# A change to a kernel

A Trainium2 kernel in raw Bass. Each change is traced through the code before it is run; then its result is given, and at the end why.

## The kernel

This version passes the check below.

~~~python
import concourse.bass as bass
from concourse import mybir
from contextlib import ExitStack
B = 512
D = 128
N_TABLES = 26
F = N_TABLES + 1
P = 128
TILES = B // P
SLOTS = 32
COLS = 28
PAIR_COLS = (F + 1) // 2
CHUNKS = (PAIR_COLS + 3) // 4
H1, H2 = 512, 256
PART = 125
ONEHOT = [5, 9, 21, 22, 2, 3, 4]
GATHERED = [f for f in range(N_TABLES) if f not in ONEHOT]
FEATURE_OF_SLOT = [0] + [f + 1 for f in ONEHOT] + [f + 1 for f in GATHERED]
SLOT_ONEHOT = 1
SLOT_GATHERED = 1 + len(ONEHOT)
GROUP = 4
GROUPS = [list(range(g, min(g + GROUP, len(GATHERED)))) for g in range(0, len(GATHERED), GROUP)]
BIAS_ROW = 64
ON_DVE = []
ROWS_AFTER = [[(0, 1), (1, 3), (3, 5), (5, 5)], [(0, 1), (1, 2), (2, 3), (3, 5)], [(0, 1), (1, 1), (1, 2), (2, 3)]]
RING = 5
MADE_FIRST = 4
RING_ACT = 4
def by_act(rows, c):
    return c == rows - 1 or rows > 8 and c == rows // 2
LAST = TILES - 1
BATCH = 32
BATCHES = [(t, s) for t in range(TILES) for s in range(0, P, BATCH)]
PARTS_POOL = [(0, 64), (64, 96)]
PIECES = [(t, 0, H1) for t in range(LAST)] + [(LAST, 0, H1 // 2), (LAST, H1 // 2, H1)]
def order():
    n, groups = len(ONEHOT), len(GROUPS)
    def rows(t, first, end=groups):
        return [x for g in range(first, min(end, groups)) for x in (("rows", t, g), ("out", "rows", t, g))]
    steps = [("make", 0, 0), ("split", 0), ("make", 0, 1), ("out", "dense")]
    for i in range(n):
        steps += [("onehot", i)]
        if i + 1 < n:
            steps += [("split", i + 1), ("make", i + 1, 0), ("make", i + 1, 1)]
        else:
            steps += [("weights", 0)]
        steps += [("out", "onehot", i)]
        if i >= 1:
            steps += rows(0, i - 1, i)
    steps += rows(0, n - 1)
    def pairs(b):
        return [("gram", b), ("pairs", b)]
    for t in range(LAST):
        for q in range(4):
            steps += pairs(4 * t + q)
            if t == 0:
                steps += [*rows(t + 1, *ROWS_AFTER[t][q]), ("weights", q + 1)]
            elif q == 0:
                steps += rows(t + 1, *ROWS_AFTER[t][q])
            elif q == 1:
                steps += [("one", t - 1), *rows(t + 1, *ROWS_AFTER[t][q])]
            elif q == 2:
                steps += [("hidden", t - 1), ("out", "hidden", t - 1), *rows(t + 1, *ROWS_AFTER[t][q])]
            else:
                steps += [("bias", t - 1), ("two", t - 1), *rows(t + 1, *ROWS_AFTER[t][q])]
        steps += [("parts", t)]
    t, b = LAST - 1, 4 * LAST
    return steps + [*rows(LAST, 3, 4), ("one", t), *rows(LAST, 4), ("hidden", t), ("out", "hidden", t),
                    *pairs(b), *pairs(b + 1), *pairs(b + 2), *pairs(b + 3), ("parts", LAST), ("bias", t), ("two", t),
                    ("one", LAST), ("one", LAST + 1), ("hidden", LAST), ("out", "hidden", LAST), ("bias", LAST),
                    ("hidden", LAST + 1), ("out", "hidden", LAST + 1), ("two", LAST)]
def tower(nc, dense, ids, ids_by_table, tables, w1_pairs, w1_dense, b1, w2, b2, w3, identity, row_ids,
          pair_mask, out):
    fp32, f32r, i32 = mybir.dt.float32, mybir.dt.float32r, mybir.dt.int32
    ALU, ACT = mybir.AluOpType, mybir.ActivationFunctionType
    n_onehot = len(ONEHOT)
    rows_per_part = [tables[f].shape[0] // PART for f in ONEHOT]
    max_rows = max(rows_per_part)
    with ExitStack() as ctx:
        def sb(name, shape, dt=fp32):
            return ctx.enter_context(nc.sbuf_tensor(name, shape, dt))
        def sem(name):
            return ctx.enter_context(nc.semaphore(name))
        index = sb("index", [P, TILES, N_TABLES], i32)
        onehot_ids = [sb(f"onehot_ids{i}", [P, B], i32) for i in range(3)]
        ident = sb("ident", [P, P])
        row_id = sb("row_id", [P, 4, max_rows])
        mask = sb("mask", [P, CHUNKS], i32)
        dense_rows = sb("dense_rows", [P, TILES, D])
        rows = sb("rows", [P, 2, len(GATHERED), D])
        XT = sb("XT", [P, TILES, P, SLOTS])
        tables_raw = sb("tables_raw", [P, 2 * max_rows * D])
        table = [tables_raw[:, i * max_rows * D:(i + 1) * max_rows * D].rearrange("p (r d) -> p r d", d=D)
                 for i in range(2)]
        table_hi = [sb(f"table_hi{i}", [P, max_rows, D], f32r) for i in range(2)]
        table_lo = [sb(f"table_lo{i}", [P, max_rows, D], f32r) for i in range(2)]
        onehot_dve = [sb(f"onehot_dve{i}", [P, B], f32r) for i in range(RING)]
        onehot_act = [sb(f"onehot_act{i}", [P, B], f32r) for i in range(RING_ACT)]
        distance = sb("distance", [P, B])
        Z = sb("Z", [P, CHUNKS, 2, P])
        w1_raw = tables_raw[:, 0:CHUNKS * H1].rearrange("p (c n) -> p c n", n=H1)
        w1d = sb("w1d", [P, 2, H1])
        w2s = sb("w2s", [P, H1 // P, H2])
        Zp = [sb(f"Z_{x}", [P, 2, CHUNKS, P], f32r) for x in "hl"]
        denseT = [sb(f"denseT_{x}", [P, TILES, P], f32r) for x in "hl"]
        w1p = [sb(f"w1p_{x}", [P, CHUNKS, H1], f32r) for x in "hl"]
        w1s = [sb(f"w1s_{x}", [P, H1], f32r) for x in "hl"]
        ones = sb("ones", [1, P])
        h1 = sb("h1", [P, 2, H1])
        h1T = sb("h1T", [P, H1 // P, P])
        b2s = sb("b2s", [1, H2])
        w3s = sb("w3s", [P, H2])
        h2w = sb("h2w", [P, H2])
        y = sb("y", [P, TILES])
        gram = ctx.enter_context(nc.psum_tensor("gram", [P, 4, 512], fp32))
        featT = ctx.enter_context(nc.psum_tensor("featT", [P, 2, 512], fp32))
        ps1 = [ctx.enter_context(nc.psum_tensor("ps1", [P, H1], fp32))[:, :]] * LAST
        ps1 += [gram[:, half, 0:H1 // 2] for half in range(2)]
        ps2 = ctx.enter_context(nc.psum_tensor("ps2", [P, 512], fp32))[:, 0:H2]
        index_loaded = sem("index_loaded")
        row_id_loaded = sem("row_id_loaded")
        ident_loaded = sem("ident_loaded")
        mask_loaded = sem("mask_loaded")
        ids_loaded = [sem(f"ids_loaded{i}") for i in range(3)]
        dense_loaded = sem("dense_loaded")
        w1d_loaded = sem("w1d_loaded")
        w1_loaded = sem("w1_loaded")
        w2_loaded = sem("w2_loaded")
        table_loaded = [sem(f"table_loaded{i}") for i in range(2)]
        gathered = [[sem(f"gathered{t}_{g}") for g in range(len(GROUPS))] for t in range(TILES)]
        padded = sem("padded")
        w1_summed = sem("w1_summed")
        weights_hi = sem("weights_hi")
        weights_lo = sem("weights_lo")
        bias_row = sem("bias_row")
        hi_ready = sem("hi_ready")
        lo_ready = sem("lo_ready")
        onehot_ready = sem("onehot_ready")
        distance_ready = sem("distance_ready")
        onehot_ready_act = sem("onehot_ready_act")
        onehot_used = sem("onehot_used")
        featT_ready = sem("featT_ready")
        featT_act = sem("featT_act")
        featT_dve = sem("featT_dve")
        dense_hi = sem("dense_hi")
        dense_lo = sem("dense_lo")
        gram_ready = sem("gram_ready")
        base_copied = sem("base_copied")
        pairs_done = sem("pairs_done")
        Zhi_ready = sem("Zhi_ready")
        Zlo_ready = sem("Zlo_ready")
        Zhi_pool = sem("Zhi_pool")
        Zlo_pool = sem("Zlo_pool")
        ps1_ready = sem("ps1_ready")
        h1_ready = sem("h1_ready")
        ps2_ready = sem("ps2_ready")
        h2_ready = sem("h2_ready")
        ones_ready = sem("ones_ready")
        y_ready = sem("y_ready")
        stored = sem("stored")
        banks = [("dense",)] + [s for s in order() if s[0] in ("rows", "hidden")]
        act_banks = [s[1:] for s in order() if s[0] == "out" and s[1:] not in ON_DVE]
        dve_banks = [s[1:] for s in order() if s[0] == "out" and s[1:] in ON_DVE]
        blocks = [(i, c) for i in range(n_onehot) for c in range(rows_per_part[i])]
        dve_blocks = [b for b in blocks if not by_act(rows_per_part[b[0]], b[1])]
        act_blocks = [b for b in blocks if by_act(rows_per_part[b[0]], b[1])]
        def written(bank):
            if bank[0] == "onehot":
                return onehot_used, sum(rows_per_part[:bank[1] + 1])
            return featT_ready, banks.index(bank) + 1
        def copied_out(bank):
            if bank in act_banks:
                return featT_act, act_banks.index(bank) + 1
            return featT_dve, dve_banks.index(bank) + 1
        def bank_to_XT(bank):
            if bank[0] == "onehot":
                src = gram[:, bank[1] % 4, :]
                return XT[:, :, :, SLOT_ONEHOT + bank[1]], src.rearrange("d (p t) -> d t p", t=TILES)
            src = featT[:, banks.index(bank) % 2, :]
            if bank[0] == "dense":
                return XT[:, :, :, 0], src.rearrange("d (t p) -> d t p", t=TILES)
            _, t, g = bank
            k = len(GROUPS[g])
            s = SLOT_GATHERED + GROUPS[g][0]
            return (XT[:, t, :, s:s + k].rearrange("d p s -> d s p"),
                    src[:, 0:k * P].rearrange("d (s p) -> d s p", s=k))
        def pair_block(batch, i, j, first, count):
            t, s0 = BATCHES[batch]
            bank = 2 * (batch % 2)
            src = gram[32 * i:32 * i + 32, bank:bank + 2, 0:4 * 4 * COLS]
            at = COLS * i + first
            src = src.rearrange("p b (q c) -> p b q c", q=4)[:, :, :, at:at + 4 * (count - 1) + 1:4]
            dst = Z[32 * j:32 * j + 32, 0:count, t % 2, s0:s0 + BATCH]
            dst = dst.rearrange("p k (b q i) -> p b q k i", b=2, q=4)[:, :, :, :, i]
            return dst, src
        def pairs_of(t):
            return 16 * sum(b[0] <= t for b in BATCHES)
        tail = slice(0, BIAS_ROW + 1)
        weights = [((w1_summed, 1), w1s[0][:, :], w1s[1][:, :], w1d[:, 0, :])]
        weights += [((w1_loaded, 16 * 3), w1p[0][:, c, :], w1p[1][:, c, :], w1_raw[:, c, :])
                    for c in range(CHUNKS - 1)]
        weights += [((w1_loaded, 16 * 3), w1p[0][tail, CHUNKS - 1, :], w1p[1][tail, CHUNKS - 1, :],
                     w1_raw[tail, CHUNKS - 1, :])]
        block = ctx.enter_context(nc.Block())
        @block.sync
        def _(sp):
            def load_table(i):
                r = rows_per_part[i]
                if i >= 3:
                    sp.wait_ge(onehot_ready, sum(b[0] <= i - 3 for b in dve_blocks))
                    sp.wait_ge(onehot_ready_act, sum(b[0] <= i - 3 for b in act_blocks))
                sp.dma_start(onehot_ids[i % 3][0:PART, :],
                             ids_by_table[i:i + 1, :].to_broadcast([PART, B])).then_inc(ids_loaded[i % 3], 16)
                if i >= 2:
                    sp.wait_ge(hi_ready, i - 1)
                    sp.wait_ge(lo_ready, i - 1)
                sp.dma_start(table[i % 2][0:PART, 0:r, :],
                             tables[ONEHOT[i]].rearrange("(p r) d -> p r d", r=r)).then_inc(table_loaded[i % 2], 16)
            sp.dma_start(index[:, :, :], ids.rearrange("(p t) f -> p t f", t=TILES)).then_inc(index_loaded, 16)
            sp.dma_start(row_id[:, :, :], row_ids).then_inc(row_id_loaded, 16)
            load_table(0)
            sp.dma_start(ident[:, :], identity).then_inc(ident_loaded, 16)
            sp.dma_start(dense_rows[:, :, :], dense.rearrange("(p t) d -> p t d", t=TILES)).then_inc(dense_loaded, 16)
            load_table(1)
            sp.dma_start(mask[:, :], pair_mask).then_inc(mask_loaded, 16)
            load_table(2)
            sp.dma_start(w1d[:, :, :], w1_dense.rearrange("(c p) n -> p c n", c=2)).then_inc(w1d_loaded, 16)
            sp.dma_start(w2s[:, :, :], w2.rearrange("(c p) n -> p c n", p=P)).then_inc(w2_loaded, 16)
            sp.dma_start(b2s[:, :], b2.unsqueeze(0)).then_inc(w2_loaded, 16)
            sp.dma_start(w3s[:, :], w3.rearrange("n o -> o n").to_broadcast([P, H2])).then_inc(w2_loaded, 16)
            for i in range(3, n_onehot):
                load_table(i)
            sp.wait_ge(hi_ready, n_onehot)
            sp.wait_ge(lo_ready, n_onehot)
            sp.dma_start(w1_raw[:, 0:CHUNKS - 1, :], w1_pairs[:, 0:CHUNKS - 1, :]).then_inc(w1_loaded, 16)
            sp.dma_start(w1_raw[0:BIAS_ROW, CHUNKS - 1, :], w1_pairs[0:BIAS_ROW, CHUNKS - 1, :]).then_inc(w1_loaded, 16)
            sp.dma_start(w1_raw[BIAS_ROW:BIAS_ROW + 1, CHUNKS - 1, :], b1.unsqueeze(0)).then_inc(w1_loaded, 16)
            sp.wait_ge(y_ready, TILES)
            sp.dma_start(out.rearrange("(p t) n -> p (t n)", t=TILES), y[:, :]).then_inc(stored, 16)
            sp.wait_ge(stored, 16)
        @block.gpsimd
        def _(pool):
            pool.wait_ge(index_loaded, 16)
            for t in range(TILES):
                for g, group in enumerate(GROUPS):
                    if t >= 2:
                        pool.wait_ge(*written(("rows", t - 2, g)))
                    for k in group:
                        f = GATHERED[k]
                        pool.indirect_dma_start(
                            rows[:, t % 2, k, :], None, tables[f],
                            bass.IndirectOffsetOnAxis(ap=index[:, t, f:f + 1], axis=0),
                        ).then_inc(gathered[t][g], 16)
            pool.wait_ge(ps1_ready, LAST - 1)
            for n, (first, end) in enumerate(PARTS_POOL):
                pool.wait_ge(pairs_done, 16 * (4 * LAST + end // BATCH))
                whole = Z[:, :, LAST % 2, first:end]
                high = Zp[0][:, LAST % 2, :, first:end]
                nc.gpsimd.tensor_copy(high, whole).then_inc(Zhi_pool, 1)
                pool.wait_ge(Zhi_pool, n + 1)
                nc.gpsimd.tensor_tensor(Zp[1][:, LAST % 2, :, first:end], whole, high.bitcast(fp32),
                                        ALU.subtract).then_inc(Zlo_pool, 1)
        @block.scalar
        def _(act):
            def copy(dst, src):
                return nc.scalar.activation(dst, src, ACT.Copy)
            for step, *a in order():
                if step == "split":
                    i, = a
                    r = rows_per_part[i]
                    act.wait_ge(table_loaded[i % 2], 16 * (i // 2 + 1))
                    if i >= 2:
                        act.wait_ge(*written(("onehot", i - 2)))
                    copy(table_hi[i % 2][0:PART, 0:r, :], table[i % 2][0:PART, 0:r, :]).then_inc(hi_ready, 1)
                elif step == "make" and a[1] == 1:
                    i = a[0]
                    act.wait_ge(row_id_loaded, 16)
                    act.wait_ge(ids_loaded[i % 3], 16 * (i // 3 + 1))
                    for n, (_, c) in enumerate(act_blocks):
                        if act_blocks[n][0] != i:
                            continue
                        if n:
                            act.wait_ge(onehot_ready_act, n)
                        nc.scalar.activation(distance[0:PART, :], onehot_ids[i % 3][0:PART, :], ACT.Abs,
                                             bias=row_id[0:PART, 2 + int(rows_per_part[i] == max_rows), c:c + 1],
                                             ).then_inc(distance_ready, 1)
                        act.wait_ge(distance_ready, n + 1)
                        if n >= RING_ACT:
                            act.wait_ge(onehot_used, blocks.index(act_blocks[n - RING_ACT]) + 1)
                        nc.scalar.activation(onehot_act[n % RING_ACT][0:PART, :], distance[0:PART, :], ACT.Relu,
                                             bias=1.0, scale=-1.0).then_inc(onehot_ready_act, 1)
                elif step == "out" and a[0] == "hidden":
                    bank = tuple(a)
                    t, first, end = PIECES[a[1]]
                    act.wait_ge(*written(bank))
                    if t >= 1:
                        act.wait_ge(ps2_ready, t)
                    src = featT[:, banks.index(bank) % 2, 0:end - first].rearrange("n (c p) -> n c p", p=P)
                    copy(h1T[:, first // P:end // P, :], src).then_inc(featT_act, 1)
                elif step == "out" and tuple(a) in act_banks:
                    act.wait_ge(*written(tuple(a)))
                    dst, src = bank_to_XT(tuple(a))
                    if a[0] == "dense":
                        copy(denseT[0][:, :, :], src).then_inc(dense_hi, 1)
                    copy(dst, src).then_inc(featT_act, 1)
                elif step == "weights":
                    piece, = a
                    act.wait_ge(*weights[piece][0])
                    _, high, _, raw = weights[piece]
                    copy(high, raw).then_inc(weights_hi, 1)
                elif step == "pairs":
                    batch, = a
                    t = BATCHES[batch][0]
                    if t >= 2:
                        act.wait_ge(Zlo_ready, 2 * (t - 1))
                    act.wait_ge(gram_ready, batch + 1)
                    for i in range(4):
                        for j in range(4):
                            count = len(range(j, PAIR_COLS, 4))
                            dst, src = pair_block(batch, i, j, PAIR_COLS - 1 + j, count)
                            copy(dst, src).then_inc(base_copied, 1)
                elif step == "one":
                    piece, = a
                    t, first, end = PIECES[piece]
                    act.wait_ge(ps1_ready, piece + 1)
                    if t >= 2:
                        act.wait_ge(*written(("hidden", t - 2)))
                    nc.scalar.activation(h1[:, t % 2, first:end], ps1[piece], ACT.Relu).then_inc(h1_ready, 1)
        @block.vector
        def _(dve):
            def low(dst, whole, high):
                return nc.vector.tensor_tensor(dst, whole, high.bitcast(fp32), ALU.subtract)
            nc.vector.memset(XT[:, :, :, F:SLOTS], 0.0).then_inc(padded, 1)
            nc.vector.memset(Z[BIAS_ROW:P, CHUNKS - 1, :, :], 1.0).then_inc(bias_row, 1)
            nc.vector.memset(ones[:, :], 1.0).then_inc(ones_ready, 1)
            dve.wait_ge(row_id_loaded, 16)
            for step, *a in order():
                if step == "split":
                    i, = a
                    r = rows_per_part[i]
                    dve.wait_ge(hi_ready, i + 1)
                    if i >= 2:
                        dve.wait_ge(*written(("onehot", i - 2)))
                    low(table_lo[i % 2][0:PART, 0:r, :], table[i % 2][0:PART, 0:r, :],
                        table_hi[i % 2][0:PART, 0:r, :]).then_inc(lo_ready, 1)
                elif step == "make":
                    i, rest = a
                    r = rows_per_part[i]
                    dve.wait_ge(ids_loaded[i % 3], 16 * (i // 3 + 1))
                    for n, (_, c) in enumerate(dve_blocks):
                        if dve_blocks[n][0] != i or (c >= min(MADE_FIRST, r)) != rest:
                            continue
                        if n >= RING:
                            dve.wait_ge(onehot_used, blocks.index(dve_blocks[n - RING]) + 1)
                        nc.vector.tensor_scalar(onehot_dve[n % RING][0:PART, :], onehot_ids[i % 3][0:PART, :],
                                                row_id[0:PART, int(r == max_rows), c:c + 1], None,
                                                ALU.is_equal).then_inc(onehot_ready, 1)
                elif step == "out" and a[0] == "dense":
                    dve.wait_ge(dense_hi, 1)
                    dve.wait_ge(featT_act, 1)
                    low(denseT[1][:, :, :], featT[:, 0, :].rearrange("d (t p) -> d t p", t=TILES),
                        denseT[0][:, :, :]).then_inc(dense_lo, 1)
                elif step == "out" and tuple(a) in dve_banks:
                    dve.wait_ge(*written(tuple(a)))
                    nc.vector.tensor_copy(*bank_to_XT(tuple(a))).then_inc(featT_dve, 1)
                elif step == "weights":
                    piece, = a
                    if piece == 0:
                        dve.wait_ge(w1d_loaded, 16)
                        nc.vector.tensor_tensor(w1d[:, 0, :], w1d[:, 0, :], w1d[:, 1, :],
                                                ALU.add).then_inc(w1_summed, 1)
                    dve.wait_ge(weights_hi, piece + 1)
                    _, high, lo, raw = weights[piece]
                    low(lo, raw, high).then_inc(weights_lo, 1)
                elif step == "pairs":
                    batch, = a
                    if batch == 0:
                        dve.wait_ge(mask_loaded, 16)
                    for i in range(4):
                        dve.wait_ge(base_copied, 16 * batch + 4 * (i + 1))
                        for j in range(4):
                            count = len(range(j, PAIR_COLS - 1, 4))
                            dst, src = pair_block(batch, i, j, j, count)
                            m = mask[32 * j:32 * j + 32, 0:count].unsqueeze(1).unsqueeze(1)
                            nc.vector.copy_predicated(dst, m.to_broadcast([32, 2, 4, count]),
                                                      src).then_inc(pairs_done, 1)
                elif step == "parts":
                    t, = a
                    if t == 0:
                        dve.wait_ge(bias_row, 1)
                    dve.wait_ge(pairs_done, pairs_of(t))
                    if t >= 2:
                        dve.wait_ge(ps1_ready, t - 1)
                    pieces = [(slice(0, 2), slice(0, P)), (slice(2, CHUNKS), slice(0, P))]
                    if t == LAST:
                        pieces = [(slice(0, CHUNKS), slice(P - BATCH, P))]
                    for n, (c, samples) in enumerate(pieces):
                        whole = Z[:, c, t % 2, samples]
                        high = Zp[0][:, t % 2, c, samples]
                        nc.vector.tensor_copy(high, whole).then_inc(Zhi_ready, 1)
                        dve.wait_ge(Zhi_ready, 2 * t + n + 1)
                        low(Zp[1][:, t % 2, c, samples], whole, high).then_inc(Zlo_ready, 1)
                elif step == "two":
                    t, = a
                    dve.wait_ge(ps2_ready, t + 1)
                    if t >= 1:
                        dve.wait_ge(y_ready, t)
                    nc.vector.scalar_tensor_tensor(h2w[:, :], ps2, 0.0, w3s[:, :], ALU.max,
                                                   ALU.mult).then_inc(h2_ready, 1)
                    dve.wait_ge(h2_ready, t + 1)
                    nc.vector.reduce_sum(y[:, t:t + 1], h2w[:, :], mybir.AxisListType.X).then_inc(y_ready, 1)
        @block.tensor
        def _(pe):
            def bank_free(bank):
                n = banks.index(bank)
                if n >= 2:
                    pe.wait_ge(*copied_out(banks[n - 2]))
                if n == 2:
                    pe.wait_ge(dense_lo, 1)
            def product(dst, x, w, first, last):
                for n, (i, j) in enumerate(((0, 0), (0, 1), (1, 0))):
                    mm = nc.tensor.matmul(dst, x[i], w[j], start=first and n == 0, stop=last and n == 2)
                return mm
            pe.wait_ge(ident_loaded, 16)
            pe.wait_ge(dense_loaded, 16)
            for t in range(TILES):
                last = nc.tensor.transpose(featT[:, 0, t * P:(t + 1) * P], dense_rows[:, t, :], ident[:, :])
            last.then_inc(featT_ready, 1)
            for step, *a in order():
                if step == "onehot":
                    i, = a
                    if i >= 4:
                        pe.wait_ge(*copied_out(("onehot", i - 4)))
                    pe.wait_ge(hi_ready, i + 1)
                    pe.wait_ge(lo_ready, i + 1)
                    r = rows_per_part[i]
                    for c in range(r):
                        if by_act(r, c):
                            m = act_blocks.index((i, c))
                            pe.wait_ge(onehot_ready_act, m + 1)
                            x = onehot_act[m % RING_ACT]
                        else:
                            m = dve_blocks.index((i, c))
                            pe.wait_ge(onehot_ready, m + 1)
                            x = onehot_dve[m % RING]
                        for part in (table_hi, table_lo):
                            last = nc.tensor.matmul(gram[:, i % 4, :], part[i % 2][0:PART, c, :], x[0:PART, :],
                                                    start=(c == 0 and part is table_hi),
                                                    stop=(c == r - 1 and part is table_lo))
                        last.then_inc(onehot_used, 1)
                elif step == "rows":
                    t, g = a
                    n = banks.index(("rows", t, g))
                    bank_free(("rows", t, g))
                    pe.wait_ge(gathered[t][g], 16 * len(GROUPS[g]))
                    for s, k in enumerate(GROUPS[g]):
                        last = nc.tensor.transpose(featT[:, n % 2, s * P:(s + 1) * P], rows[:, t % 2, k, :],
                                                   ident[:, :])
                    last.then_inc(featT_ready, 1)
                elif step == "gram":
                    batch, = a
                    t, s0 = BATCHES[batch]
                    bank = 2 * (batch % 2)
                    pe.wait_ge(padded, 1)
                    for b in (("onehot", n_onehot - 1), ("rows", t, len(GROUPS) - 2), ("rows", t, len(GROUPS) - 1)):
                        pe.wait_ge(*copied_out(b))
                    if batch >= 2:
                        pe.wait_ge(pairs_done, 16 * (batch - 1))
                    for q in range(BATCH // 4):
                        s = s0 + 4 * q
                        last = nc.tensor.matmul(gram[:, bank + q // 4, q % 4 * 4 * COLS:(q % 4 + 1) * 4 * COLS],
                                                XT[:, t, s:s + 4, :], XT[:, t, s:s + 4, 0:COLS],
                                                start=True, stop=True)
                    last.then_inc(gram_ready, 1)
                elif step == "one":
                    piece, = a
                    t, first, end = PIECES[piece]
                    cols = slice(first, end)
                    if t == 0:
                        pe.wait_ge(weights_lo, len(weights))
                        pe.wait_ge(dense_lo, 1)
                    elif t < LAST:
                        pe.wait_ge(h1_ready, t)
                    else:
                        pe.wait_ge(pairs_done, 16 * (len(BATCHES) - 1))
                    product(ps1[piece], [x[:, t, :] for x in denseT], [w[:, cols] for w in w1s], True, False)
                    for c in range(CHUNKS):
                        if t < LAST:
                            pe.wait_ge(Zlo_ready, 2 * t + c // 2 + 1)
                        elif c == 0:
                            pe.wait_ge(Zlo_ready, 2 * LAST + 1)
                            pe.wait_ge(Zlo_pool, len(PARTS_POOL))
                        k = P if c < CHUNKS - 1 else BIAS_ROW + 1
                        last = product(ps1[piece], [x[0:k, t % 2, c, :] for x in Zp],
                                       [w[0:k, c, cols] for w in w1p], False, c == CHUNKS - 1)
                    last.then_inc(ps1_ready, 1)
                elif step == "hidden":
                    piece, = a
                    t, first, end = PIECES[piece]
                    n = banks.index(("hidden", piece))
                    bank_free(("hidden", piece))
                    pe.wait_ge(h1_ready, piece + 1)
                    for c in range(first, end, P):
                        last = nc.tensor.transpose(featT[:, n % 2, c - first:c - first + P], h1[:, t % 2, c:c + P],
                                                   ident[:, :])
                    last.then_inc(featT_ready, 1)
                elif step == "bias":
                    t, = a
                    if t == 0:
                        pe.wait_ge(ones_ready, 1)
                        pe.wait_ge(w2_loaded, 16 * 3)
                    else:
                        pe.wait_ge(h2_ready, t)
                    nc.tensor.matmul(ps2, ones[:, :], b2s[:, :], start=True, stop=False)
                elif step == "two":
                    t, = a
                    for c in range(H1 // P):
                        for piece, (tile, first, _) in enumerate(PIECES):
                            if tile == t and first == c * P:
                                pe.wait_ge(*copied_out(("hidden", piece)))
                        last = nc.tensor.matmul(ps2, h1T[:, c, :], w2s[:, c, :], start=False,
                                                stop=c == H1 // P - 1)
                    last.then_inc(ps2_ready, 1)
def kernel(**inputs):
    import numpy as np
    import concourse.bacc as bacc
    from concourse.bass_utils import run_bass_kernel_spmd
    w1 = np.asarray(inputs["W_top1"])
    w1_pairs = np.zeros((P, CHUNKS, H1), w1.dtype)
    pair_mask = np.zeros((P, CHUNKS), np.int32)
    for k in range(PAIR_COLS):
        c, j = divmod(k, 4)
        for s in range(F):
            near = k + 1 <= s <= k + 13
            pair_mask[32 * j + s, c] = near and k < PAIR_COLS - 1
            if k == PAIR_COLS - 1:
                partner = F - 1 if s < PAIR_COLS - 1 else None
            else:
                partner = None if s == k else k if near else k + 13
            if partner is not None:
                a, b = sorted((FEATURE_OF_SLOT[s], FEATURE_OF_SLOT[partner]))
                w1_pairs[32 * j + s, c] = w1[D + a * F - a * (a + 1) // 2 + b - a - 1]
    w1_dense = np.concatenate([w1[0:D], w1[-D:]])
    ids = np.asarray(inputs["ids"])
    sizes = [inputs[f"tbl_{f}"].shape[0] // PART for f in ONEHOT]
    row_ids = np.zeros((P, 4, max(sizes)), np.float32)
    for w, r in enumerate((min(sizes), max(sizes))):
        row_ids[:, w, 0:r] = np.arange(P)[:, None] * r + np.arange(r)[None, :]
        row_ids[:, 2 + w, 0:r] = -row_ids[:, w, 0:r]
    nc = bacc.Bacc("TRN2", target_bir_lowering=False, num_devices=1)
    arrays = {}
    def given(name, a):
        arrays[name] = np.ascontiguousarray(a)
        return nc.dram_tensor(name, arrays[name].shape, mybir.dt.from_np(arrays[name].dtype),
                              kind="ExternalInput").ap()
    out = nc.dram_tensor("out_0", (B, 1), mybir.dt.float32, kind="ExternalOutput").ap()
    tower(
        nc,
        given("dense", inputs["r_dense_features"]),
        given("ids", ids),
        given("ids_by_table", ids.T[ONEHOT]),
        [given(f"tbl_{f}", inputs[f"tbl_{f}"]) for f in range(N_TABLES)],
        given("w1_pairs", w1_pairs),
        given("w1_dense", w1_dense),
        given("b1", inputs["b_top1"]),
        given("w2", inputs["W_top2"]),
        given("b2", inputs["b_top2"]),
        given("w3", inputs["W_top3"]),
        given("identity", np.eye(P, dtype=np.float32)),
        given("row_ids", row_ids),
        given("pair_mask", pair_mask),
        out,
    )
    result = run_bass_kernel_spmd(nc, [arrays], core_ids=[0])
    return result.results[0]["out_0"]
~~~

## The check

Each version is built for the chip and then run in the instruction-level simulator with its race detector on. The run must end, and the outputs must be finite and agree with the reference within bounds. A version can fail by a data race, a semaphore race, a deadlock, NaN or inf, wrong values, a read of memory that it has not written, or a refusal by the build. The simulator fills memory that was never written with NaN and refuses most reads of bytes that still belong to an earlier tile.

## Change 1, to the kernel above

~~~diff
--- before.py
+++ after.py
@@ -14,18 +14,24 @@
 H1, H2 = 512, 256
 PART = 125
 ONEHOT = [5, 9, 21, 22, 2, 3, 4]
-GATHERED = [f for f in range(N_TABLES) if f not in ONEHOT]
+PARTLY, PARTLY_FROM = 6, 2
+GATHERED = [f for f in range(N_TABLES) if f not in ONEHOT + [PARTLY]] + [PARTLY]
 FEATURE_OF_SLOT = [0] + [f + 1 for f in ONEHOT] + [f + 1 for f in GATHERED]
 SLOT_ONEHOT = 1
 SLOT_GATHERED = 1 + len(ONEHOT)
 GROUP = 4
 GROUPS = [list(range(g, min(g + GROUP, len(GATHERED)))) for g in range(0, len(GATHERED), GROUP)]
+def group(t, g):
+    return [k for k in GROUPS[g] if t < PARTLY_FROM or GATHERED[k] != PARTLY]
 BIAS_ROW = 64
 ON_DVE = []
 ROWS_AFTER = [[(0, 1), (1, 3), (3, 5), (5, 5)], [(0, 1), (1, 2), (2, 3), (3, 5)], [(0, 1), (1, 1), (1, 2), (2, 3)]]
-RING = 5
-MADE_FIRST = 4
-RING_ACT = 4
+WARM_UP = 12
+N = len(ONEHOT)
+PARTLY_STEPS = [[[], [], [], []], [[("split", N)], [("make", N, 0)], [("make", N, 1), ("onehot", N), ("out", "onehot", N)], []], [[]] * 4]
+RING = 7
+MADE_FIRST = 6
+RING_ACT = 3
 def by_act(rows, c):
     return c == rows - 1 or rows > 8 and c == rows // 2
 LAST = TILES - 1
@@ -37,13 +43,17 @@
     n, groups = len(ONEHOT), len(GROUPS)
     def rows(t, first, end=groups):
         return [x for g in range(first, min(end, groups)) for x in (("rows", t, g), ("out", "rows", t, g))]
-    steps = [("make", 0, 0), ("split", 0), ("make", 0, 1), ("out", "dense")]
+    steps = [("make", 0, 0), ("split", 0), ("make", 0, 1)]
     for i in range(n):
         steps += [("onehot", i)]
+        if i == 0:
+            steps += [("dense",)]
         if i + 1 < n:
             steps += [("split", i + 1), ("make", i + 1, 0), ("make", i + 1, 1)]
         else:
             steps += [("weights", 0)]
+        if i == 0:
+            steps += [("out", "dense")]
         steps += [("out", "onehot", i)]
         if i >= 1:
             steps += rows(0, i - 1, i)
@@ -55,14 +65,18 @@
             steps += pairs(4 * t + q)
             if t == 0:
                 steps += [*rows(t + 1, *ROWS_AFTER[t][q]), ("weights", q + 1)]
+                steps += PARTLY_STEPS[t][q]
             elif q == 0:
-                steps += rows(t + 1, *ROWS_AFTER[t][q])
+                steps += rows(t + 1, *ROWS_AFTER[t][q]) + PARTLY_STEPS[t][q]
             elif q == 1:
                 steps += [("one", t - 1), *rows(t + 1, *ROWS_AFTER[t][q])]
+                steps += PARTLY_STEPS[t][q]
             elif q == 2:
                 steps += [("hidden", t - 1), ("out", "hidden", t - 1), *rows(t + 1, *ROWS_AFTER[t][q])]
+                steps += PARTLY_STEPS[t][q]
             else:
                 steps += [("bias", t - 1), ("two", t - 1), *rows(t + 1, *ROWS_AFTER[t][q])]
+                steps += PARTLY_STEPS[t][q]
         steps += [("parts", t)]
     t, b = LAST - 1, 4 * LAST
     return steps + [*rows(LAST, 3, 4), ("one", t), *rows(LAST, 4), ("hidden", t), ("out", "hidden", t),
@@ -74,7 +88,7 @@
     fp32, f32r, i32 = mybir.dt.float32, mybir.dt.float32r, mybir.dt.int32
     ALU, ACT = mybir.AluOpType, mybir.ActivationFunctionType
     n_onehot = len(ONEHOT)
-    rows_per_part = [tables[f].shape[0] // PART for f in ONEHOT]
+    rows_per_part = [tables[f].shape[0] // PART for f in ONEHOT + [PARTLY]]
     max_rows = max(rows_per_part)
     with ExitStack() as ctx:
         def sb(name, shape, dt=fp32):
@@ -105,7 +119,7 @@
         denseT = [sb(f"denseT_{x}", [P, TILES, P], f32r) for x in "hl"]
         w1p = [sb(f"w1p_{x}", [P, CHUNKS, H1], f32r) for x in "hl"]
         w1s = [sb(f"w1s_{x}", [P, H1], f32r) for x in "hl"]
-        ones = sb("ones", [1, P])
+        ones = sb("ones", [P, P])
         h1 = sb("h1", [P, 2, H1])
         h1T = sb("h1T", [P, H1 // P, P])
         b2s = sb("b2s", [1, H2])
@@ -158,14 +172,23 @@
         ones_ready = sem("ones_ready")
         y_ready = sem("y_ready")
         stored = sem("stored")
-        banks = [("dense",)] + [s for s in order() if s[0] in ("rows", "hidden")]
+        banks = [("dense",)] + [s for s in order() if s[0] in ("rows", "hidden") or s == ("onehot", n_onehot)]
         act_banks = [s[1:] for s in order() if s[0] == "out" and s[1:] not in ON_DVE]
         dve_banks = [s[1:] for s in order() if s[0] == "out" and s[1:] in ON_DVE]
-        blocks = [(i, c) for i in range(n_onehot) for c in range(rows_per_part[i])]
+        blocks = [(i, c) for i in range(n_onehot + 1) for c in range(rows_per_part[i])]
         dve_blocks = [b for b in blocks if not by_act(rows_per_part[b[0]], b[1])]
         act_blocks = [b for b in blocks if by_act(rows_per_part[b[0]], b[1])]
+        def block(ring, i):
+            return ring[0:PART, 0:B if i < n_onehot else (TILES - PARTLY_FROM) * P]
+        def ids_of(i):
+            ids = onehot_ids[i % 3][0:PART, :]
+            if i < n_onehot:
+                return ids
+            return ids.rearrange("c (p t) -> c t p", t=TILES)[:, PARTLY_FROM:TILES, :]
+        def as_ids(block, i):
+            return block if i < n_onehot else block.rearrange("c (t p) -> c t p", p=P)
         def written(bank):
-            if bank[0] == "onehot":
+            if bank[0] == "onehot" and bank[1] < n_onehot:
                 return onehot_used, sum(rows_per_part[:bank[1] + 1])
             return featT_ready, banks.index(bank) + 1
         def copied_out(bank):
@@ -173,6 +196,9 @@
                 return featT_act, act_banks.index(bank) + 1
             return featT_dve, dve_banks.index(bank) + 1
         def bank_to_XT(bank):
+            if bank == ("onehot", n_onehot):
+                src = featT[:, banks.index(bank) % 2, 0:(TILES - PARTLY_FROM) * P]
+                return (XT[:, PARTLY_FROM:TILES, :, F - 1], src.rearrange("d (t p) -> d t p", p=P))
             if bank[0] == "onehot":
                 src = gram[:, bank[1] % 4, :]
                 return XT[:, :, :, SLOT_ONEHOT + bank[1]], src.rearrange("d (p t) -> d t p", t=TILES)
@@ -180,7 +206,7 @@
             if bank[0] == "dense":
                 return XT[:, :, :, 0], src.rearrange("d (t p) -> d t p", t=TILES)
             _, t, g = bank
-            k = len(GROUPS[g])
+            k = len(group(t, g))
             s = SLOT_GATHERED + GROUPS[g][0]
             return (XT[:, t, :, s:s + k].rearrange("d p s -> d s p"),
                     src[:, 0:k * P].rearrange("d (s p) -> d s p", s=k))
@@ -201,51 +227,60 @@
                     for c in range(CHUNKS - 1)]
         weights += [((w1_loaded, 16 * 3), w1p[0][tail, CHUNKS - 1, :], w1p[1][tail, CHUNKS - 1, :],
                      w1_raw[tail, CHUNKS - 1, :])]
-        block = ctx.enter_context(nc.Block())
-        @block.sync
+        program = ctx.enter_context(nc.Block())
+        @program.sync
         def _(sp):
-            def load_table(i):
-                r = rows_per_part[i]
+            def load_ids(i):
                 if i >= 3:
                     sp.wait_ge(onehot_ready, sum(b[0] <= i - 3 for b in dve_blocks))
                     sp.wait_ge(onehot_ready_act, sum(b[0] <= i - 3 for b in act_blocks))
                 sp.dma_start(onehot_ids[i % 3][0:PART, :],
                              ids_by_table[i:i + 1, :].to_broadcast([PART, B])).then_inc(ids_loaded[i % 3], 16)
+            def load_table(i):
+                r = rows_per_part[i]
                 if i >= 2:
                     sp.wait_ge(hi_ready, i - 1)
                     sp.wait_ge(lo_ready, i - 1)
                 sp.dma_start(table[i % 2][0:PART, 0:r, :],
-                             tables[ONEHOT[i]].rearrange("(p r) d -> p r d", r=r)).then_inc(table_loaded[i % 2], 16)
+                             tables[(ONEHOT + [PARTLY])[i]].rearrange("(p r) d -> p r d", r=r)).then_inc(table_loaded[i % 2], 16)
             sp.dma_start(index[:, :, :], ids.rearrange("(p t) f -> p t f", t=TILES)).then_inc(index_loaded, 16)
             sp.dma_start(row_id[:, :, :], row_ids).then_inc(row_id_loaded, 16)
+            load_ids(0)
             load_table(0)
             sp.dma_start(ident[:, :], identity).then_inc(ident_loaded, 16)
             sp.dma_start(dense_rows[:, :, :], dense.rearrange("(p t) d -> p t d", t=TILES)).then_inc(dense_loaded, 16)
+            load_ids(1)
             load_table(1)
             sp.dma_start(mask[:, :], pair_mask).then_inc(mask_loaded, 16)
+            load_ids(2)
             load_table(2)
             sp.dma_start(w1d[:, :, :], w1_dense.rearrange("(c p) n -> p c n", c=2)).then_inc(w1d_loaded, 16)
             sp.dma_start(w2s[:, :, :], w2.rearrange("(c p) n -> p c n", p=P)).then_inc(w2_loaded, 16)
             sp.dma_start(b2s[:, :], b2.unsqueeze(0)).then_inc(w2_loaded, 16)
             sp.dma_start(w3s[:, :], w3.rearrange("n o -> o n").to_broadcast([P, H2])).then_inc(w2_loaded, 16)
             for i in range(3, n_onehot):
+                load_ids(i)
                 load_table(i)
+            load_ids(n_onehot)
             sp.wait_ge(hi_ready, n_onehot)
             sp.wait_ge(lo_ready, n_onehot)
             sp.dma_start(w1_raw[:, 0:CHUNKS - 1, :], w1_pairs[:, 0:CHUNKS - 1, :]).then_inc(w1_loaded, 16)
             sp.dma_start(w1_raw[0:BIAS_ROW, CHUNKS - 1, :], w1_pairs[0:BIAS_ROW, CHUNKS - 1, :]).then_inc(w1_loaded, 16)
             sp.dma_start(w1_raw[BIAS_ROW:BIAS_ROW + 1, CHUNKS - 1, :], b1.unsqueeze(0)).then_inc(w1_loaded, 16)
+            sp.wait_ge(weights_hi, len(weights))
+            sp.wait_ge(weights_lo, len(weights))
+            load_table(n_onehot)
             sp.wait_ge(y_ready, TILES)
             sp.dma_start(out.rearrange("(p t) n -> p (t n)", t=TILES), y[:, :]).then_inc(stored, 16)
             sp.wait_ge(stored, 16)
-        @block.gpsimd
+        @program.gpsimd
         def _(pool):
             pool.wait_ge(index_loaded, 16)
             for t in range(TILES):
-                for g, group in enumerate(GROUPS):
+                for g in range(len(GROUPS)):
                     if t >= 2:
                         pool.wait_ge(*written(("rows", t - 2, g)))
-                    for k in group:
+                    for k in group(t, g):
                         f = GATHERED[k]
                         pool.indirect_dma_start(
                             rows[:, t % 2, k, :], None, tables[f],
@@ -260,7 +295,7 @@
                 pool.wait_ge(Zhi_pool, n + 1)
                 nc.gpsimd.tensor_tensor(Zp[1][:, LAST % 2, :, first:end], whole, high.bitcast(fp32),
                                         ALU.subtract).then_inc(Zlo_pool, 1)
-        @block.scalar
+        @program.scalar
         def _(act):
             def copy(dst, src):
                 return nc.scalar.activation(dst, src, ACT.Copy)
@@ -281,13 +316,13 @@
                             continue
                         if n:
                             act.wait_ge(onehot_ready_act, n)
-                        nc.scalar.activation(distance[0:PART, :], onehot_ids[i % 3][0:PART, :], ACT.Abs,
+                        nc.scalar.activation(as_ids(block(distance, i), i), ids_of(i), ACT.Abs,
                                              bias=row_id[0:PART, 2 + int(rows_per_part[i] == max_rows), c:c + 1],
                                              ).then_inc(distance_ready, 1)
                         act.wait_ge(distance_ready, n + 1)
                         if n >= RING_ACT:
                             act.wait_ge(onehot_used, blocks.index(act_blocks[n - RING_ACT]) + 1)
-                        nc.scalar.activation(onehot_act[n % RING_ACT][0:PART, :], distance[0:PART, :], ACT.Relu,
+                        nc.scalar.activation(block(onehot_act[n % RING_ACT], i), block(distance, i), ACT.Relu,
                                              bias=1.0, scale=-1.0).then_inc(onehot_ready_act, 1)
                 elif step == "out" and a[0] == "hidden":
                     bank = tuple(a)
@@ -326,13 +361,13 @@
                     if t >= 2:
                         act.wait_ge(*written(("hidden", t - 2)))
                     nc.scalar.activation(h1[:, t % 2, first:end], ps1[piece], ACT.Relu).then_inc(h1_ready, 1)
-        @block.vector
+        @program.vector
         def _(dve):
             def low(dst, whole, high):
                 return nc.vector.tensor_tensor(dst, whole, high.bitcast(fp32), ALU.subtract)
+            nc.vector.memset(ones[:, :], 1.0).then_inc(ones_ready, 1)
             nc.vector.memset(XT[:, :, :, F:SLOTS], 0.0).then_inc(padded, 1)
             nc.vector.memset(Z[BIAS_ROW:P, CHUNKS - 1, :, :], 1.0).then_inc(bias_row, 1)
-            nc.vector.memset(ones[:, :], 1.0).then_inc(ones_ready, 1)
             dve.wait_ge(row_id_loaded, 16)
             for step, *a in order():
                 if step == "split":
@@ -352,7 +387,7 @@
                             continue
                         if n >= RING:
                             dve.wait_ge(onehot_used, blocks.index(dve_blocks[n - RING]) + 1)
-                        nc.vector.tensor_scalar(onehot_dve[n % RING][0:PART, :], onehot_ids[i % 3][0:PART, :],
+                        nc.vector.tensor_scalar(as_ids(block(onehot_dve[n % RING], i), i), ids_of(i),
                                                 row_id[0:PART, int(r == max_rows), c:c + 1], None,
                                                 ALU.is_equal).then_inc(onehot_ready, 1)
                 elif step == "out" and a[0] == "dense":
@@ -409,7 +444,7 @@
                                                    ALU.mult).then_inc(h2_ready, 1)
                     dve.wait_ge(h2_ready, t + 1)
                     nc.vector.reduce_sum(y[:, t:t + 1], h2w[:, :], mybir.AxisListType.X).then_inc(y_ready, 1)
-        @block.tensor
+        @program.tensor
         def _(pe):
             def bank_free(bank):
                 n = banks.index(bank)
@@ -421,20 +456,23 @@
                 for n, (i, j) in enumerate(((0, 0), (0, 1), (1, 0))):
                     mm = nc.tensor.matmul(dst, x[i], w[j], start=first and n == 0, stop=last and n == 2)
                 return mm
-            pe.wait_ge(ident_loaded, 16)
-            pe.wait_ge(dense_loaded, 16)
-            for t in range(TILES):
-                last = nc.tensor.transpose(featT[:, 0, t * P:(t + 1) * P], dense_rows[:, t, :], ident[:, :])
-            last.then_inc(featT_ready, 1)
+            pe.wait_ge(ones_ready, 1)
+            for _ in range(WARM_UP):
+                nc.tensor.matmul(ps2[:, 0:P], ones[:, :], ones[:, :], start=True, stop=True)
             for step, *a in order():
                 if step == "onehot":
                     i, = a
-                    if i >= 4:
+                    if i == n_onehot:
+                        bank_free(("onehot", i))
+                    elif i >= 4:
                         pe.wait_ge(*copied_out(("onehot", i - 4)))
                     pe.wait_ge(hi_ready, i + 1)
-                    pe.wait_ge(lo_ready, i + 1)
                     r = rows_per_part[i]
-                    for c in range(r):
+                    ahead = MADE_FIRST if i == 0 else 1
+                    products = [(c, part) for part in (table_hi, table_lo) for c in range(ahead)]
+                    products += [(c, part) for c in range(ahead, r) for part in (table_hi, table_lo)]
+                    bank = gram[:, i % 4, :] if i < n_onehot else featT[:, banks.index(("onehot", i)) % 2, 0:(TILES - PARTLY_FROM) * P]
+                    for c, part in products:
                         if by_act(r, c):
                             m = act_blocks.index((i, c))
                             pe.wait_ge(onehot_ready_act, m + 1)
@@ -443,11 +481,19 @@
                             m = dve_blocks.index((i, c))
                             pe.wait_ge(onehot_ready, m + 1)
                             x = onehot_dve[m % RING]
-                        for part in (table_hi, table_lo):
-                            last = nc.tensor.matmul(gram[:, i % 4, :], part[i % 2][0:PART, c, :], x[0:PART, :],
-                                                    start=(c == 0 and part is table_hi),
-                                                    stop=(c == r - 1 and part is table_lo))
-                        last.then_inc(onehot_used, 1)
+                        if part is table_lo:
+                            pe.wait_ge(lo_ready, i + 1)
+                        mm = nc.tensor.matmul(bank, part[i % 2][0:PART, c, :], block(x, i),
+                                              start=(c == 0 and part is table_hi),
+                                              stop=(c == r - 1 and part is table_lo))
+                        if part is table_lo:
+                            mm.then_inc(onehot_used if (i, c) != (n_onehot, r - 1) else featT_ready, 1)
+                elif step == "dense":
+                    pe.wait_ge(ident_loaded, 16)
+                    pe.wait_ge(dense_loaded, 16)
+                    for t in range(TILES):
+                        last = nc.tensor.transpose(featT[:, 0, t * P:(t + 1) * P], dense_rows[:, t, :], ident[:, :])
+                    last.then_inc(featT_ready, 1)
                 elif step == "rows":
                     t, g = a
                     n = banks.index(("rows", t, g))
@@ -462,7 +508,7 @@
                     t, s0 = BATCHES[batch]
                     bank = 2 * (batch % 2)
                     pe.wait_ge(padded, 1)
-                    for b in (("onehot", n_onehot - 1), ("rows", t, len(GROUPS) - 2), ("rows", t, len(GROUPS) - 1)):
+                    for b in (("onehot", n_onehot - (t < PARTLY_FROM)), ("rows", t, len(GROUPS) - 2), ("rows", t, len(GROUPS) - 1)):
                         pe.wait_ge(*copied_out(b))
                     if batch >= 2:
                         pe.wait_ge(pairs_done, 16 * (batch - 1))
@@ -511,7 +557,7 @@
                         pe.wait_ge(w2_loaded, 16 * 3)
                     else:
                         pe.wait_ge(h2_ready, t)
-                    nc.tensor.matmul(ps2, ones[:, :], b2s[:, :], start=True, stop=False)
+                    nc.tensor.matmul(ps2, ones[0:1, :], b2s[:, :], start=True, stop=False)
                 elif step == "two":
                     t, = a
                     for c in range(H1 // P):
@@ -558,7 +604,7 @@
         nc,
         given("dense", inputs["r_dense_features"]),
         given("ids", ids),
-        given("ids_by_table", ids.T[ONEHOT]),
+        given("ids_by_table", ids.T[ONEHOT + [PARTLY]]),
         [given(f"tbl_{f}", inputs[f"tbl_{f}"]) for f in range(N_TABLES)],
         given("w1_pairs", w1_pairs),
         given("w1_dense", w1_dense),
~~~

### Trace

1. Hunks in order.
 - Constants: table 6 (PARTLY) moves to the end of `GATHERED`; `group(t, g)` drops it for t >= 2. `RING` 5 to 7, `MADE_FIRST` 4 to 6, `RING_ACT` 4 to 3. `PARTLY_STEPS` and `WARM_UP` are new.
 - `order()`: a `("dense",)` step follows one-hot 0, `("out","dense")` moves later, and the table-7 steps go into t=1.
 - Setup: `rows_per_part` gains an eighth entry; `ones` becomes [P, P]; `banks` gains `("onehot", 7)`; helpers `block`, `ids_of` and `as_ids` appear; `written` and `bank_to_XT` change.
 - SP: `load_ids` is split from `load_table`; an eighth ids load and an eighth table load are added.
 - Pool: gathers loop over `group(t, g)`.
 - ACT and DVE: one-hot operands go through the helpers; the `ones` memset comes first.
 - PE: 12 warm-up matmuls into ps2; one-hot products reordered; dense transposes become a step; `gram` waits on one-hot 7 for t >= 2; `bias` reads `ones[0:1, :]`.
 - Host: `ids_by_table` has eight rows.

2. Slots. `GATHERED` is 0, 1, 7, 8, 10 to 20, 23, 24, 25, then 6: 19 entries. `GROUPS` has lengths 4, 4, 4, 4, 3, the last being [16, 17, 18] with k=18 table 6. Its XT slot is 8 + 18 = 26 = `F - 1`, matching the new `XT[:, PARTLY_FROM:TILES, :, F - 1]`. `FEATURE_OF_SLOT` feeds the weights on the host, so the permutation is consistent.

3. Can the product order for table 0 starve the ring? PE now runs the hi products for c=0..5, then the lo products for c=0..5, then the rest. `onehot_used` rises only at a lo product. DVE makes c=0..5 before `split`, occupying at most six of seven slots. The lo products wait `lo_ready` 1, which DVE's split 0 raises before `("make", 0, 1)`. The lo products run in ascending c, so the count still equals block index + 1. start falls on (0, hi) and stop on (r-1, lo). This closes, assuming table 0 has at least six rows per partition; the sizes are not printed.

4. `RING_ACT` = 3: a table contributes one or two ACT blocks. With two, table i+1's blocks 2i+2 and 2i+3 wait for blocks 2i-1 and 2i, belonging to tables i-1 and i, whose one-hot steps precede that make in `order()`. No cycle.

5. Dense moved: PE raises `featT_ready` to 1 after one-hot 0. ACT's `("out","dense")` waits 1 after make 1, and DVE's waits `dense_hi` 1 and `featT_act` 1. Bank 2 (`("rows",0,1)`) waits `dense_lo`, later on PE. Bank 0 is first overwritten there, so it closes.

6. Warm-up: `ones` is fully written by the memset and PE waits `ones_ready` 1. It writes ps2, whose next use is the bias matmul with `start=True` on the same engine. The Trainium skill's PSUM page says matmul writes land in issue order, so nothing collides.

7. Table 7 loads. `load_ids(7)` writes buffer 1 after the blocks of tables up to 4 are made; its readers wait 16*(7//3+1) = 48, from loads 1, 4 and 7. `load_table(7)` writes `table[1]`, sharing `tables_raw` with `w1_raw`; SP first waits `weights_hi` and `weights_lo` at 5, the length of `weights`. Readers wait `table_loaded[1]` 64, from loads 1, 3, 5 and 7. Closed.

8. Table 7 compute. `ids_of(7)` has shape [125, 2, 128], and `as_ids` of a 256-column block has the same. PE writes 256 columns of a featT bank after `bank_free`. Its last lo product increments `featT_ready` instead of `onehot_used`, matching `written(("onehot", 7))`. No later block waits for the missing ring increment. `gram` for t >= 2 waits for this bank's copy into slot 26. Whether table 6's size fits `row_ids` depends on input shapes not printed.

9. Gathers for t >= 2. Pool runs `for k in group(t, g):`. For t=2, g=4 it yields [16, 17], since k=18 is dropped. Each DMA does `.then_inc(gathered[t][g], 16)`, so `gathered[2][4]` ends at 32. For t=0 and t=1 it ends at 48.

10. Does PE's rows step follow suit? One PE hunk ends at `n = banks.index(("rows", t, g))` (old line 453, new 499), and the next begins at `t, s0 = BATCHES[batch]` (old 462, new 508). The offset is 46 on both sides, so the eight lines between are unchanged. They include `pe.wait_ge(gathered[t][g], 16 * len(GROUPS[g]))` and `for s, k in enumerate(GROUPS[g]):`.

 With g=4, `len(GROUPS[4])` is 3, so PE waits for 48. For t=0 and t=1 this is met. For t=2 the semaphore stops at 32: no other line increments `gathered[2][4]`, since each (t, g) has its own semaphore.

11. Is the step reached? `ROWS_AFTER[1]` is [(0,1),(1,2),(2,3),(3,5)], so after batch 7 `order()` emits rows(2,3) and rows(2,4). PE runs it unconditionally. It blocks there; ACT's out for rows(2,4) waits for a `featT_ready` that never comes; later grams and ps1 never follow, so `y_ready` never reaches 4 and SP waits for ever. Pool's t=3 gathers wait only on t=1 rows and add nothing to that semaphore.

12. Could another failure come first? Before rows(2,4), the traced ring, bank and table reuses are all ordered. The consumer's unchanged `GROUPS[g]` would also transpose a third, stale rows slot, but the wait precedes it. The riskiest mismatch is therefore 48 awaited against 32 supplied, certain on every schedule. The forecast is a hang of PE at rows(2,4).

Verdict before the run: it deadlocks (chance of passing: 3 in 100).

### Result

The version deadlocked.

~~~text
DeadlockException: Deadlock detected!
simulate(): machine quiescent with 24 timeline(s) still parked — deadlock:
  core 0 I-107: parked on SemWait { wait: SyncWait { sync_type: semaphore, id: 161, ant_name: Some("y_ready"), wait_mode: sem_ge_imm, wait_value: Some(4), wait_reg: None }, receive_overhead_ns: 0 }
  core 0 I-1178: parked on SemWait { wait: SyncWait { sync_type: semaphore, id: 150, ant_name: Some("base_copied"), wait_mode: sem_ge_imm, wait_value: Some(132), wait_reg: None }, receive_overhead_ns: 7 }
  core 0 I-1979: parked on SemWait { wait: SyncWait { sync_type: semaphore, id: 127, ant_name: Some("gathered2_4"), wait_mode: sem_ge_imm, wait_value: Some(48), wait_reg: None }, receive_overhead_ns: 29 }
[cut]
~~~

## Trying a fix

Steps 9 to 11 found this fault. PE's I-1979 is parked on `gathered2_4` at 48, against 32 supplied. SP's `y_ready` 4 and DVE's `base_copied` 132 (16 * 8 + 4, batch 8) follow from it. Both unchanged `GROUPS[g]` lines in PE's `rows` step need `group(t, g)`.

~~~diff
--- before.py
+++ after.py
@@ -499,6 +499,6 @@
                     n = banks.index(("rows", t, g))
                     bank_free(("rows", t, g))
-                    pe.wait_ge(gathered[t][g], 16 * len(GROUPS[g]))
-                    for s, k in enumerate(GROUPS[g]):
+                    pe.wait_ge(gathered[t][g], 16 * len(group(t, g)))
+                    for s, k in enumerate(group(t, g)):
                         last = nc.tensor.transpose(featT[:, n % 2, s * P:(s + 1) * P], rows[:, t % 2, k, :],
                                                    ident[:, :])
~~~

PE now waits for 32 at g=4 when t is 2 or 3, and transposes the two slots that Pool gathers and `bank_to_XT` copies. Earlier tiles keep 48. Table 6 fills slot 26 through one-hot 7, whose copy the `gram` step awaits. The hidden risk is the host's `sizes`, which omits `PARTLY`: values are right only if table 6 has one of the two row counts already used. Chance of passing: 90 in 100.

The patched version passed the check.

The passing run confirms that 32 is the reachable count at g=4 for t=2 and t=3, and the values show that table 6's row count fits `row_ids`; the patched version was not run on a chip. The patch cures the fault and gives up nothing of the change. The wait line and the loop line were not tested apart. The host's `sizes` still omits `PARTLY`, so a table 6 of another size would need mending there.

## Why change 1 failed

A wait for at least a count needs increments that reach it. PE's wait stands for all the gathers of a group, so here Pool and PE have to count the same list. The rule comes from the code's arithmetic. Before the change Pool looped over `GROUPS` itself, so both sides agreed for every tile. A chip would hang as well, by inference: the Trainium skill's page on debugging hangs lists unsatisfiable semaphore waits as a cause.

The trace in hindsight. The forecast of the trace was right. Steps 9 to 11 decided it, and they hold.

Step 3 assumed "at least six rows per partition" for table 0, and step 8 left the `row_ids` fit open, since table sizes are not printed. The patched version keeps those lines and passes, so the check's inputs satisfy both. Step 10 inferred the unchanged consumer lines from hunk offsets; the patch found them as inferred. The stale third slot of step 12 is no longer transposed in the patched version.

To carry over. When a change alters how many increments a semaphore gets, for every tile or only for some, recount the increments against every wait on that semaphore, including consumer lines that the diff does not touch.
